# A change to a kernel

A Trainium2 kernel in raw Bass for eight cores. Each change is traced through the code before it is run; then its result is given, and at the end why.

## The inputs

The reference program's inputs, by name, type and shape, before any split over the cores:

~~~text
L0_attn_x: float32 [2, 1024, 128]
L0_attn_W_qkv: float32 [128, 384]
L0_attn_b_qkv: float32 [384]
L0_attn_W_proj: float32 [128, 128]
L0_attn_b_proj: float32 [128]
L0_ffn_gate_w: float32 [128, 16]
L0_ffn_gate_b: float32 [16]
L0_ffn_shared_wg: float32 [128, 64]
L0_ffn_shared_wu: float32 [128, 64]
L0_ffn_shared_wd: float32 [64, 128]
L0_ffn_experts_wg: float32 [16, 128, 64]
L0_ffn_experts_wu: float32 [16, 128, 64]
L0_ffn_experts_wd: float32 [16, 64, 128]
~~~

## The kernel

This version passes the check below. Parts that the changes do not touch are left out, as marked.

~~~python
from contextlib import ExitStack
import numpy as np
from concourse import mybir
F32 = mybir.dt.float32
F32R = mybir.dt.float32r
BF16 = mybir.dt.bfloat16
ALU = mybir.AluOpType
ACT = mybir.ActivationFunctionType
AX_X = mybir.AxisListType.X
CORES = 8
P = 128
B, T, C = 2, 1024, 128
H = 16
DH = C // H
E = 16
I = 64
NCH = E // 2
N = NCH + 1
EPS = 1e-5
SHARING = CORES // B
OWN = T // SHARING
NT = T // P
NI = OWN // P
SLAB = 512
NS = T // SLAB
TPS = SLAB // P
BANK = 512
# ... lines 28 to 39 stand in the diff
def slopes():
    start = 2.0 ** (-(2.0 ** -(np.log2(H) - 3)))
    return np.array([start * start ** i for i in range(H)], np.float32)
# ... lines 43 to 51 left out
def key_columns(core):
    pos = order_of(core)
    at = np.concatenate([pos[:SLAB], pos[:OWN], pos[SLAB:]])
# ... lines 55 to 57 left out
def key_column(p, s, i):
    if p == 1:
        return AGAIN + OWN + s * P
    return (AGAIN if s < NI and i == 0 else 0) + s * P
def positions(core):
    sl = slopes().astype(np.float64)
    pos = order_of(core)
    first = pos[:OWN].min()
# ... lines 66 to 82 stand in the diff
    d = np.abs(np.arange(P)[:, None] - np.arange(P)[None, :])
    table = -0.5 * sl[None, :, None] * d[:, None, :]
    sel = np.zeros((SEL, NCH, 2, I), bf)
# ... lines 86 to 93 left out
EARLY = {"identity": P, "gate_w": E, "gate_b": E}
# ... lines 95 to 97 left out
def lay_out(w):
    early = {"identity": np.eye(P, dtype=np.float32), "gate_w": w["gate_w"], "gate_b": np.tile(w["gate_b"], (P, 1))}
    late = {
        "w_q": w["W_qkv"][:, :C], "w_k": w["W_qkv"][:, C:2 * C], "w_v": w["W_qkv"][:, 2 * C:], "w_proj": w["W_proj"],
        "b_q": np.tile(w["b_qkv"][:C], (P, 1)), "b_k": w["b_qkv"][C:2 * C].reshape(C, 1),
        "b_v": np.tile(w["b_qkv"][2 * C:], (P, 1)), "b_proj": np.tile(w["b_proj"], (P, 1)),
# ... lines 104 to 114 left out
def columns(array, widths):
    views, at = [], 0
# ... lines 117 to 125 left out
DEPTH2 = 4
RING = 4
HID = 3
# ... lines 129 to 137 stand in the diff
    with ExitStack() as ctx:
        def sem(name):
            return ctx.enter_context(nc.semaphore(name))
        def sb(name, cols, dt=F32):
            return ctx.enter_context(nc.sbuf_tensor(name, [P, cols], dt))[:, :]
# ... lines 143 to 146 left out
        ident, gate_w, gate_b = columns(early, EARLY)
# ... lines 148 to 167 left out
        silu = [silu_all[:, k * SLAB:(k + 1) * SLAB] for k in range(HID)]
        hid = [hid_all[:, k * SLAB:(k + 1) * SLAB] for k in range(HID)]
        gated = [sb(f"gated{k}", SLAB) for k in range(2)]
        hid_parts = [[sb(f"hidden_{k}{c}", SLAB, F32R) for c in range(RING)] for k in ("high", "low")]
# ... lines 172 to 191 stand in the diff
        recip = sb("recip", NI * NG * GH).rearrange("p (g i j) -> p g i j", g=NG, i=NI)
        junk = silu_all[:, 0:2 * SLAB].rearrange("p (n t) -> p n t", n=2)
        y_sb = gated[0].rearrange("p (n t) -> p n t", n=2)
        y_first = hid_all[:, 0:NG * NI * GH * DV].rearrange("p (g i j k) -> p g i j k", g=NG, i=NI, j=GH)
# ... lines 196 to 200 left out
        ps = ctx.enter_context(nc.psum_tensor("psum", [P, 8 * BANK], F32))
        bank = [ps[:, b * BANK:(b + 1) * BANK] for b in range(8)]
        gate_ps, up_ps, wt_ps, aux_ps, shared_ps, out_ps = bank[0:2], bank[2:4], bank[4], bank[5], bank[6], bank[7]
        tile_ps, score_ps, acc_ps = bank[0:2], bank[2:4], (bank[4], bank[7])
        yt_ps, mx_ps = aux_ps[:, 0:NI * GH * JW], bank[6][:, 0:OWN]
# ... lines 206 to 208 left out
        early_s, late_s, select_s, ident_bf_s = sem("early"), sem("late"), sem("select"), sem("identity_bf_in")
        raw_s = [sem(f"raw_weights_{k}") for k in range(4)]
        rows_init_s, zeros_s = sem("rows_init"), sem("zeros")
# ... lines 212 to 216 left out
        v_zeros_s, v_more_zeros_s, v_ones_s = sem("v_zeros"), sem("v_more_zeros"), sem("v_ones")
        class Norm:
            def __init__(self, nth, nth_low, tile, tiles, bank_, turned, turned_low, loaded=None):
                self.nth, self.nth_low, self.tile, self.tiles, self.loaded = nth, nth_low, tile, tiles, loaded
                cols = slice(tiles.start * P, tiles.stop * P)
# ... lines 222 to 226 left out
        class Ffn:
            def __init__(self, name, ns, width, norms):
# ... lines 229 to 231 left out
                (self.logits_s, self.z_s, self.tanh_s, self.link_s, self.chosen_s, self.split_s, self.parts_s,
                 self.wt_ps_s, self.wt_s, self.gate_s, self.silu_s, self.up_s, self.gated_s, self.w_s, self.hid_s,
                 self.high_s, self.low_s, self.down_s, self.sum_s, self.turned_s, self.half_s, self.x_s) = (
                    sem(f"{name}_{k}") for k in (
# ... lines 236 to 240 left out
        norm1 = [Norm(s, s, s * TPS, tiles_of(s), (aux_ps, out_ps)[s], xT[0], xT[1], x_in_s[s]) for s in range(NS)]
        norm2 = [Norm(NS + s, None, NT + s * TPS, tiles_of(s), aux_ps, xT2, None) for s in range(NS)]
        norm3 = Norm(2 * NS, NS, 2 * NT, range(NI), aux_ps, xT[0], xT[1])
# ... lines 244 to 257 stand in the diff
        x_bias_s, proj_turned_s, proj_yt_s, proj_s, x_proj_s = (
            sem("x_bias"), sem("proj_turned"), sem("proj_yT"), sem("proj"), sem("x_proj"))
        store_s = sem("store")
        def piece(raw, w, at, size, rows=P):
            return raw, w[0][0:rows, at:at + size], w[1][0:rows, at:at + size]
        PIECES = [piece(raw_gu[:, 0:GU_FIRST], w_gu, 0, GU_FIRST), piece(raw_sd, w_dn, NCH * C, C, I),
                  piece(raw_dn, w_dn, 0, NCH * C), piece(raw_gu[:, GU_FIRST:], w_gu, GU_FIRST, GU - GU_FIRST)]
# ... lines 265 to 272 stand in the diff
            return up_ps[e % 2] if F is ffn1 else bank[e % DEPTH2][:, OWN:2 * OWN]
        def weights_of(F, e):
            return wt_ps if F is ffn1 else (wt_ps, aux_ps)[e % 2][:, 0:OWN]
# ... lines 276 to 289 left out
        def split_hidden(eng, F, n, done):
            rows = rows_of(n % N)
            eng.wait_ge(F.high_s, n + 1)
            eng.tensor_tensor(hid_parts[1][n % RING][rows, 0:F.width], hid[n % HID][rows, 0:F.width],
                              hid_parts[0][n % RING][rows, 0:F.width].bitcast(F32), ALU.subtract).then_inc(done, 1)
        with nc.Block() as block:
            @block.sync
            def _(sp):
                def load_decay(g):
                    at = g % DECAYS * GH
# ... lines 300 to 318 stand in the diff
                sp.dma_start(raw_gu[:, 0:GU_FIRST], d["gate_up"][:, 0:GU_FIRST]).then_inc(raw_s[0], 16)
                sp.dma_start(ident_bf, d["identity_bf"]).then_inc(ident_bf_s, 16)
                sp.dma_start(select[0:SEL], d["select"]).then_inc(select_s, 16)
                sp.dma_start(raw_sd, d["shared_down"]).then_inc(raw_s[1], 16)
                sp.dma_start(raw_dn, d["down"]).then_inc(raw_s[2], 16)
                sp.dma_start(raw_gu[:, GU_FIRST:], d["gate_up"][:, GU_FIRST:]).then_inc(raw_s[3], 16)
# ... lines 325 to 331 stand in the diff
                    load_decay(g)
                for g in range(NG):
                    load_group(0, g)
                for g in range(NG):
                    load_group(1, g)
                    if g < DECAYS:
                        sp.wait_ge(tile_free_s, (g + 1) * SLABS_TILES)
# ... lines 339 to 343 left out
            def _(pool):
# ... lines 345 to 360 left out
                def split_query():
                    q = q_all.rearrange("p (t c) -> p t c", c=COPIES)
                    pool.wait_ge(q_full_s, 1)
                    pool.wait_ge(rows_init_s, 32)
                    pool.tensor_copy(q[:, :, 0:3:2].bitcast(F32R),
                                     q_full.unsqueeze(2).to_broadcast([P, OWN, 2])).then_inc(q_high_s, 1)
                    pool.wait_ge(q_high_s, 1)
# ... lines 368 to 382 stand in the diff
                    pool.tensor_copy(high.bitcast(F32R), tops).then_inc(top_link_s, 1)
                    pool.wait_ge(top_link_s, G + 1)
                    pool.tensor_tensor(low, tops, high, ALU.subtract).then_inc(top_parts_s, 1)
# ... lines 386 to 396 stand in the diff
                    pool.memset(decay_all[:, n * quarter:(n + 1) * quarter], 0.0).then_inc(zeros_s, 1)
                def scale_first(g):
# ... lines 399 to 413 left out
                                   ALU.subtract).then_inc(gate_low_s, 1)
                inverse_deviation(norm1[1])
# ... lines 416 to 422 stand in the diff
                for n in range(NS * N - 1):
                    if n == 12:
                        inverse_deviation(norm2[0])
                        minus_mean(0)
                    split_hidden(pool, ffn1, n, ffn1.low_s)
                    if n == 4:
                        pool.wait_ge(v_zeros_s, 1)
                        pool.wait_ge(v_more_zeros_s, 1)
                        pool.memset(v_heads[:, :, :, DH:DV], 1.0).then_inc(v_ones_s, 1)
                    if n == 5:
                        pool.wait_ge(late_s, 16)
                        pool.tensor_scalar(b_q, b_q, SCALE, None, ALU.mult)
                        pool.tensor_scalar(w_q, w_q, SCALE, None, ALU.mult).then_inc(scaled_q_s, 1)
                    if n == 15:
# ... lines 437 to 462 stand in the diff
                        delta(G + 1 - NG)
                inverse_deviation(norm3)
                for n in range(N - 1):
                    split_hidden(pool, ffn2, n, ffn2.low_s)
            @block.scalar
            def _(act):
# ... lines 469 to 475 left out
                def normalise(s):
                    L = norm2[s]
# ... lines 478 to 489 left out
                def silu_of(F, n):
                    s, c = divmod(n, N)
                    rows = rows_of(c)
# ... lines 493 to 500 left out
                def hidden_high(F, n):
                    rows = rows_of(n % N)
# ... lines 503 to 505 left out
                    act.activation(hid_parts[0][n % RING][rows, 0:F.width], hid[n % HID][rows, 0:F.width],
                                   ACT.Copy).then_inc(F.high_s, 1)
                def sum_out(F, s):
                    act.wait_ge(F.down_s, (s + 1) * N)
                    if s > 0:
                        act.wait_ge(F.turned_s, s)
                    act.activation(out_sb[:, 0:F.width], out_ps[:, 0:F.width], ACT.Copy).then_inc(F.sum_s, 1)
                def keys_high(s):
                    act.wait_ge(k_ps_s, s + 1)
                    if s > 0:
# ... lines 516 to 535 stand in the diff
                        act.wait_ge(y_turned_s, G - 1)
                    act.activation(y_sb[:, G % 2], acc_ps[G % 2][:, 0:OWN], ACT.Copy).then_inc(y_s, 1)
                def factors(g):
                    act.wait_ge(delta_s, g + 1)
                    b = slice(g * SLABS_TILES, (g + 1) * SLABS_TILES)
                    act.activation(factor[:, b], factor[:, b], ACT.Exp).then_inc(factor_s, 1)
# ... lines 542 to 556 left out
                for n in range(NS * N):
# ... lines 558 to 565 left out
                    if n == 14:
                        turned(norm2[0])
# ... lines 568 to 575 stand in the diff
                maxima(0)
                keys_high(1)
# ... lines 578 to 586 stand in the diff
                sums(LAST - 1)
                act.activation(small[:, 1:2], small[:, 0:1], ACT.Silu)
                act.wait_ge(proj_turned_s, 1)
                act.activation(yT, gate_ps[0][:, 0:OWN], ACT.Copy).then_inc(proj_yt_s, 1)
# ... lines 591 to 601 left out
            def _(dve):
                def moments(L):
                    tile_stats(L)
                    mean_var(L)
                def tile_stats(L):
                    if L.loaded is not None:
                        dve.wait_ge(L.loaded, 16)
                    for n in L.tiles:
                        ins = dve.bn_stats(stats[:, 6 * n:6 * (n + 1)], x[:, n])
                    ins.then_inc(stats_s, 1)
                def mean_var(L):
                    dve.wait_ge(stats_s, L.nth + 1)
                    for n in L.tiles:
                        ins = dve.bn_aggr(mv[:, n], stats[:, 6 * n:6 * (n + 1)])
# ... lines 616 to 631 left out
                def route(F, s):
# ... lines 633 to 636 left out
                    for n in range(t.start, t.stop):
                        ins = dve.max(top8[:, n], sig[:, n, 0:E])
# ... lines 639 to 657 left out
                def hidden_of(F, n):
                    s, c = divmod(n, N)
                    rows, e = rows_of(c), n - s - 1
                    to = hid[n % HID][rows, 0:F.width]
# ... lines 662 to 679 left out
                def update(F, s):
                    dve.wait_ge(F.half_s, s + 1)
                    dve.wait_ge(F.turned_s, s + 1)
                    t = F.tiles[s]
                    dve.tensor_tensor(x[:, t], shared_ps[:, 0:F.width].rearrange("p (n c) -> p n c", n=F.tps), x[:, t],
                                      ALU.add).then_inc(F.x_s, 1)
                def keys_low(s):
                    high, low = k_parts
                    dve.wait_ge(k_high_s, s + 1)
                    dve.scalar_tensor_tensor(low, aux_ps, b_k, high, ALU.add,
                                             ALU.subtract).then_inc(k_low_s, 1)
                def query():
                    dve.wait_ge(q_ps_s, 1)
                    dve.wait_ge(scaled_q_s, 1)
# ... lines 694 to 703 stand in the diff
                    dve.tensor_tensor(
                        v_heads[:, s * TPS:(s + 1) * TPS, :, 0:DH],
                        aux_ps.rearrange("p (t h k) -> p t h k", t=TPS, h=H),
                        b_v.rearrange("p (h k) -> p h k", h=H).unsqueeze(1).to_broadcast([P, TPS, H, DH]),
                        ALU.add).then_inc(v_done_s, 1)
                def tile(b):
                    G, r = divmod(b, SLABS_TILES)
                    p, g = divmod(G, NG)
                    j, i = divmod(r, NI)
                    dve.wait_ge(tile_s, b + 1)
                    if p == 1:
                        dve.tensor_reduce(top[:, b:b + 1], tile_ps[b % 2], AX_X, ALU.max).then_inc(tile_free_s, 1)
                        return
                    if r == 0:
                        dve.wait_ge(decay_s[g % DECAYS], 16 * (g // DECAYS + 1))
                    if b >= 2:
                        dve.wait_ge(tile_free_s, b - 1)
# ... lines 721 to 731 stand in the diff
                    turned_ = yt_ps.rearrange("p (i j k) -> p i j k", i=NI, j=GH)[:, :, :, 0:DV]
                    if p == 0:
# ... lines 734 to 736 left out
                    dve.tensor_tensor(y_both[:, g % 2], turned_, y_first[:, g], ALU.add).then_inc(y_read_s, 1)
                    dve.wait_ge(y_read_s, G + 1)
                    dve.reciprocal(recip[:, g], y_both[:, g % 2, :, :, DH]).then_inc(recip_s, 1)
                    dve.wait_ge(recip_s, g + 1)
                    dve.tensor_tensor(
# ... lines 742 to 748 stand in the diff
                for L in norm1:
                    normalise(L)
# ... lines 751 to 761 left out
                for n in range(NS * N):
# ... lines 763 to 768 left out
                    if n == 11:
                        update(ffn1, 0)
                        dve.wait_ge(ffn1.x_s, 1)
                        moments(norm2[0])
                    if n == 15:
# ... lines 774 to 795 stand in the diff
                        dve.tensor_tensor(xs, xs, b_proj.unsqueeze(1).to_broadcast([P, NI, C]),
                                          ALU.add).then_inc(x_bias_s, 1)
                for G in range(LAST - 3, LAST):
# ... lines 799 to 801 left out
                dve.tensor_tensor(x[:, 0:NI], gate_ps[1][:, 0:OWN].rearrange("p (n c) -> p n c", n=NI), x[:, 0:NI],
                                  ALU.add).then_inc(x_proj_s, 1)
# ... lines 804 to 821 left out
            def _(pe):
                def turn(L):
                    for k, n in enumerate(L.tiles):
                        pe.wait_ge(xn_s, L.tile + k + 1)
                        ins = pe.transpose(L.ps[:, k * P:(k + 1) * P], x_n[:, n], ident)
                    ins.then_inc(xn_ps_s, 1)
                def logits(F, s):
                    pe.wait_ge(xt_low_s, F.norms[s].nth_low + 1)
                    to = logits_of(F, s)
                    for k in range(F.tps):
                        cols = slice((s * F.tps + k) * P, (s * F.tps + k + 1) * P)
                        pe.matmul(to[:, k].rearrange("p w e -> p (w e)"), xT[0][:, cols], w_gate, start=True,
                                  stop=False, skip_group_check=True)
                        ins = pe.matmul(to[:, k, 0], xT[1][:, cols], w_gate[:, 0:E], start=False, stop=True,
                                        skip_group_check=True)
                    ins.then_inc(F.logits_s, 1)
                def turn_weights(F, s):
# ... lines 839 to 841 left out
                    for n in range(F.tiles[s].start, F.tiles[s].stop):
                        ins = pe.transpose(aux_ps[0:3 * E].bitcast(BF16)[:, n * P:(n + 1) * P],
                                           wts_parts[:, n].rearrange("p k e -> p (k e)"), ident_bf)
                    ins.then_inc(F.wt_ps_s, 1)
                def product(F, out, at, s):
                    for k, (a, b) in enumerate(PARTS2):
                        ins = pe.matmul(out, w_gu[a][:, at:at + P], xT[b][:, F.cols[s]], start=(k == 0), stop=(k == 2))
# ... lines 849 to 887 left out
                def down(F, n):
# ... lines 889 to 895 left out
                    for k, (a, b) in enumerate(PARTS2):
# ... lines 897 to 900 left out
                        ins = pe.matmul(out_ps[:, 0:F.width], w_dn[a][rows, at:at + C],
# ... lines 902 to 904 left out
                def turn_sum(F, s):
# ... lines 906 to 911 left out
                    for k in range(F.tps):
                        ins = pe.transpose(shared_ps[:, k * P:(k + 1) * P], out_sb[:, k * P:(k + 1) * P], ident)
                    ins.then_inc(F.turned_s, 1)
                def keep_clock(bank_, times):
                    for _ in range(times):
                        pe.matmul(bank_, w_gu[0][:, 0:P], xT[0][:, T - SLAB:], start=True, stop=True)
# ... lines 918 to 937 left out
                def keys(s):
                    pe.matmul(aux_ps, w_k, xT2[:, s * SLAB:(s + 1) * SLAB], start=True, stop=True).then_inc(k_ps_s, 1)
                def query():
                    for i in range(NI):
                        ins = pe.matmul(shared_ps[:, i * P:(i + 1) * P], xT2[:, i * P:(i + 1) * P], w_q,
# ... lines 943 to 956 stand in the diff
                        ins = pe.matmul(aux_ps[:, n * P:(n + 1) * P], xT2[:, at:at + P], w_v, start=True, stop=True)
                    ins.then_inc(v_s, 1)
                def before(n):
                    if n == 11:
                        turn_sum(ffn1, 0)
                    if n == 14:
                        pe.wait_ge(ffn1.wt_s, NS)
                        turn(norm2[0])
# ... lines 965 to 973 stand in the diff
                        keys(0)
                        pe.wait_ge(ffn1.x_s, 1)
                        query()
                def tile(b):
                    G, r = divmod(b, SLABS_TILES)
                    p, g = divmod(G, NG)
# ... lines 980 to 1024 stand in the diff
                    p, g = divmod(G, NG)
                    if w == 0:
                        pe.wait_ge(v_done_s, 1)
                        pe.wait_ge(ffn1.hid_s, NS * N)
                    if G == 1 and s == 0:
                        pe.wait_ge(ffn1.sum_s, NS)
                    if p == 1 and g == 0 and s == 0:
                        pe.wait_ge(v_done_s, 2)
                    if p == 0 and s < NI:
                        pe.wait_ge(decayed_s, g * NI + s + 1)
                    else:
                        pe.wait_ge(exp_s, exps_of(w))
# ... lines 1037 to 1044 stand in the diff
                    pe.wait_ge(y_s, G + 1)
                    if G == 0:
                        pe.wait_ge(v_done_s, NS)
                    else:
                        pe.wait_ge(y_read_s, G)
                    for i in range(NI):
                        ins = pe.transpose(yt_ps[:, i * P:(i + 1) * P], y_sb[:, G % 2, i * P:(i + 1) * P], ident)
                    ins.then_inc(y_turned_s, 1)
# ... lines 1053 to 1064 left out
                pe.wait_ge(ident_bf_s, 16)
                pe.wait_ge(select_s, 16)
                gate_up(ffn1, 2)
# ... lines 1068 to 1109 stand in the diff
                keep_clock(score_ps[1], 4)
                pe.wait_ge(y_out_s, NG)
                for i in range(NI):
                    ins = pe.transpose(gate_ps[0][:, i * P:(i + 1) * P], y[:, i], ident)
                ins.then_inc(proj_turned_s, 1)
                pe.wait_ge(proj_yt_s, 1)
                for i in range(NI):
                    ins = pe.matmul(gate_ps[1][:, i * P:(i + 1) * P], yT[:, i * P:(i + 1) * P], w_proj,
# ... lines 1118 to 1156 left out
~~~

## The check

Each version is built for the chip and then run in the instruction-level simulator with its race detector on. The run must end, and the outputs must be finite and agree with the reference within bounds. A version can fail by a data race, a semaphore race, a deadlock, NaN or inf, wrong values, a read of memory that it has not written, or a refusal by the build. The simulator fills memory that was never written with NaN and refuses most reads of bytes that still belong to an earlier tile.

## Change 1, to the kernel above

~~~diff
--- before.py
+++ after.py
@@ -28,12 +28,14 @@
 GH = 4
 NG = H // GH
 JW = 32
-VW = JW
+VW = 16
 DV = DH + 1
+VT = H * VW + JW - VW
 COPIES = 4
 STAGED = 2
 FIXED = COPIES - 1
 KEYS = T + OWN
+RAW = T + SLAB
 AGAIN = SLAB
 SEL = 96
 SCALE = float(DH) ** -0.5
@@ -66,17 +68,18 @@
     at, block = key_columns(core)
     mine = pos[block * P] // P
     coef = (at // P < mine) + 0.5 * (at // P == mine)
-    k_fixed = np.zeros((GH, DH, KEYS), np.float32)
+    staged = np.concatenate([np.arange(SLAB + OWN), np.arange(T, RAW)])
+    k_fixed = np.zeros((GH, DH, RAW), np.float32)
     k_fixed[:, 0:2] = -1
-    k_fixed[:, 2:4] = coef * (at - first)
-    k_fixed[:, 4:6] = coef
+    k_fixed[:, 2:4, staged] = coef * (at - first)
+    k_fixed[:, 4:6, staged] = coef
     since = (pos[:OWN] - first).reshape(NI, P).T
     q_all = np.zeros((P, NI, H, DH, COPIES), np.float32)
     for n, part in enumerate(two_parts(sl)):
         q_all[:, :, :, 2 + n, FIXED] = part
     for n, part in enumerate(two_parts(-sl * since[:, :, None])):
         q_all[:, :, :, 4 + n, FIXED] = part
-    return {"q_all": q_all.reshape(P, -1), "k_fixed": k_fixed.reshape(GH * DH, KEYS)}
+    return {"q_all": q_all.reshape(P, -1), "k_fixed": k_fixed.reshape(GH * DH, RAW)}
 def tables():
     bf = mybir.dt.np(BF16)
     sl = slopes().astype(np.float64)
@@ -129,9 +132,8 @@
 SLABS_TILES = GH * NI
 PAIR = 2
 UNITS = GH * TPS // PAIR
-LEAD = 13
-PV_LAG = 2
-SLOTS = 3
+LEAD = 16
+SLOTS = 4
 DECAYS = 2
 LAST = NS * NG
 def build_program(nc, d, x_in, x_out):
@@ -172,20 +174,21 @@
         out_sb = sb("out_sum", SLAB)
         xT2 = sb("xT2", T)
         k_parts = [sb(f"keys_{k}", SLAB) for k in ("high", "low")]
-        raw_rows = sb("raw_rows", STAGED * KEYS).rearrange("p (g t) -> p g t", g=STAGED)
+        raw_rows = sb("raw_rows", STAGED * RAW).rearrange("p (g t) -> p g t", g=STAGED)
         k_rows = sb("k_rows", NG * KEYS, F32R).rearrange("p (g t) -> p g t", g=NG)
         q_full = sb("q_full", OWN)
         q_all = sb("q_all", OWN * COPIES)
         q_blocks = q_all.rearrange("p (i g r) -> p i g r", i=NI, g=NG)
-        q_plain = sb("q_plain", NG * OWN, F32R).rearrange("p (g t) -> p g t", g=NG)
-        q_less_top = [sb(f"q_less_top{k}", OWN, F32R) for k in range(2)]
-        v = sb("v", NT * H * VW)
-        v_heads = v.rearrange("p (t h k) -> p t h k", t=NT, h=H)
+        q_heads = sb("q_heads", NG * GH * OWN, F32R).rearrange("p (g j t) -> p g j t", g=NG, j=GH)
+        q_turned = sb("q_turned", NG * OWN).rearrange("p (g t) -> p g t", g=NG)
+        v = sb("v", NT * VT)
+        v_tiles = v.rearrange("p (t k) -> p t k", t=NT)
+        v_heads = v_tiles[:, :, 0:H * VW].rearrange("p t (h k) -> p t h k", h=H)
         decay_all = sb("decay", DECAYS * GH * (P + SLAB))
         decay = decay_all.rearrange("p (h t) -> p h t", h=DECAYS * GH)
         decay_exp = sb("decay_exp", H * P).rearrange("p (h t) -> p h t", h=H)
-        probs_all = sb("probs", SLOTS * GH * PAIR * OWN)
-        probs = probs_all.rearrange("p (w j s t) -> p w j s t", w=SLOTS, j=GH, s=PAIR)
+        probs_all = sb("probs", SLOTS * GH * OWN)
+        probs = probs_all.rearrange("p (w j t) -> p w j t", w=SLOTS, j=GH)
         top = sb("top", LAST * SLABS_TILES)
         factor = sb("factor", NG * SLABS_TILES)
         y_both = sb("y_both", 2 * NI * GH * DV).rearrange("p (g i j k) -> p g i j k", g=2, i=NI, j=GH)
@@ -244,14 +247,15 @@
         ffn1, ffn2 = Ffn("ffn1", NS, SLAB, norm1), Ffn("ffn2", 1, OWN, [norm3])
         k_ps_s, k_high_s, k_low_s = sem("keys_psum"), sem("keys_high"), sem("keys_low")
         q_ps_s, q_full_s, q_high_s, q_low_s = sem("q_psum"), sem("q_done"), sem("q_high"), sem("q_low")
-        q_turned_s, q_plain_s = sem("q_turned"), [sem(f"q_plain_{k}") for k in range(2)]
+        q_zeros_s, q_turned_s, q_copied_s = sem("q_zeros"), sem("q_turned"), sem("q_copied")
+        first_act_s, first_dve_s, q_heads_s = sem("first_heads_act"), sem("first_heads_dve"), sem("q_heads")
         v_s, v_done_s = sem("v_psum"), sem("v_sbuf")
         shift_link_s, shift_s, scaled_q_s = sem("shift_link"), sem("shift"), sem("q_weights_scaled")
         rows_s = [[sem(f"rows_{s}_{g}") for g in range(NG)] for s in range(NS)]
         rows_done_s = [sem(f"rows_rounded_{s}") for s in range(NS)]
         tile_s, tile_free_s, merged_s = sem("tile"), sem("tile_free"), sem("merged")
         top_link_s, top_parts_s = sem("top_link"), sem("top_parts_done")
-        top_turned_s, top_rows_s = sem("top_turned"), sem("top_rows")
+        top_turned_s, top_copied_s, top_rows_s = sem("top_turned"), sem("top_copied"), sem("top_rows")
         score_s, exp_s, decayed_s, pv_s = sem("scores"), sem("exp"), sem("decayed"), sem("pv")
         y_s, y_turned_s, y_read_s, scaled_s = sem("y"), sem("y_turned"), sem("y_read"), sem("y_scaled")
         delta_s, factor_s, recip_s, y_out_s = sem("delta"), sem("factor_exp"), sem("recip_done"), sem("y_out")
@@ -265,8 +269,7 @@
         def rows_of_head(j):
             return slice(j * JW, (j + 1) * JW)
         def exps_of(w):
-            G, s = divmod(w, TPS)
-            return G * UNITS + (s // PAIR + 1) * GH
+            return PAIR * (w + 1)
         def gate_of(F, e):
             return gate_ps[e % 2] if F is ffn1 else bank[e % DEPTH2][:, 0:OWN]
         def up_of(F, e):
@@ -300,19 +303,18 @@
                     sp.dma_start(decay[:, at:at + GH, 2 * P:3 * P],
                                  d["decay"].rearrange("p (h t) -> p h t", h=H)[:, g * GH:(g + 1) * GH]
                                  ).then_inc(decay_s[g % DECAYS], 16)
-                def load_rows(s, g, copy, part, to, start, size):
-                    rows = raw_rows[copy::COPIES, g % STAGED, to:to + size]
-                    source = k_parts[part][g * JW:(g + 1) * JW, start:start + size]
-                    sp.dma_start(rows, source).then_inc(rows_s[s][g], 16)
+                def load_rows(s, g, copy, part):
+                    times = 2 if s == 0 else 1
+                    rows = raw_rows[copy::COPIES, g % STAGED, s * T:s * T + times * SLAB]
+                    source = k_parts[part][g * JW:(g + 1) * JW].unsqueeze(1).to_broadcast([JW, times, SLAB])
+                    sp.dma_start(rows.rearrange("p (n t) -> p n t", n=times), source).then_inc(rows_s[s][g], 16)
                 def load_group(s, g):
                     if g >= STAGED:
                         sp.wait_ge(rows_done_s[s], g - STAGED + 1)
                     for copy in range(FIXED):
                         part = 0 if copy < 2 else 1
                         sp.wait_ge((k_high_s, k_low_s)[part], s + 1)
-                        load_rows(s, g, copy, part, 0 if s == 0 else AGAIN + OWN, 0, SLAB)
-                        if s == 0:
-                            load_rows(s, g, copy, part, AGAIN, 0, OWN)
+                        load_rows(s, g, copy, part)
                 sp.dma_start(x[:, 0:TPS], x_in[:, 0:TPS]).then_inc(x_in_s[0], 16)
                 sp.dma_start(early, d["early"]).then_inc(early_s, 16)
                 sp.dma_start(x[:, TPS:], x_in[:, TPS:]).then_inc(x_in_s[1], 16)
@@ -325,7 +327,7 @@
                 sp.dma_start(late, d["late"]).then_inc(late_s, 16)
                 sp.dma_start(q_all, d["q_all"]).then_inc(rows_init_s, 16)
                 sp.dma_start(raw_rows[FIXED::COPIES],
-                             d["k_fixed"].unsqueeze(1).to_broadcast([GH * DH, STAGED, KEYS])).then_inc(rows_init_s, 16)
+                             d["k_fixed"].unsqueeze(1).to_broadcast([GH * DH, STAGED, RAW])).then_inc(rows_init_s, 16)
                 sp.dma_start(decay_exp, d["decay_exp"].rearrange("p (h t) -> p h t", h=H)).then_inc(decay_exp_s, 16)
                 sp.wait_ge(zeros_s, 4)
                 for g in range(DECAYS):
@@ -368,15 +370,30 @@
                     pool.tensor_tensor(q[:, :, 1], q_full, q[:, :, 0], ALU.subtract).then_inc(q_low_s, 1)
                 def round_rows(s, g):
                     cols = slice(0, SLAB + OWN) if s == 0 else slice(SLAB + OWN, KEYS)
+                    size = cols.stop - cols.start
                     pool.wait_ge(rows_init_s, 32)
-                    pool.wait_ge(rows_s[s][g], 16 * FIXED * (2 if s == 0 else 1))
-                    pool.tensor_copy(k_rows[:, g, cols], raw_rows[:, g % STAGED, cols]).then_inc(rows_done_s[s], 1)
+                    pool.wait_ge(rows_s[s][g], 16 * FIXED)
+                    pool.tensor_copy(k_rows[:, g, cols],
+                                     raw_rows[:, g % STAGED, s * T:s * T + size]).then_inc(rows_done_s[s], 1)
+                def heads_of(g, done, before):
+                    for j in range(GH):
+                        rows = rows_of_head(j)
+                        pool.wait_ge(done, before + j)
+                        pool.tensor_copy(q_heads[rows, g, j], q_turned[rows, g]).then_inc(done, 1)
+                def plain_heads(g):
+                    pool.wait_ge(q_copied_s, g)
+                    heads_of(g, q_heads_s, (g - 1) * GH)
+                    pool.wait_ge(q_heads_s, g * GH)
+                def heads_less_top(G):
+                    pool.wait_ge(top_copied_s, G + 1)
+                    heads_of(G % NG, top_rows_s, G * GH)
+                    pool.wait_ge(top_rows_s, (G + 1) * GH)
                 def split_maxima(G):
                     p, g = divmod(G, NG)
                     if p == 0:
                         pool.wait_ge(tile_free_s, (G + 1) * SLABS_TILES)
                     else:
-                        pool.wait_ge(merged_s, 2 * (G - NG) + 2)
+                        pool.wait_ge(merged_s, G - NG + 1)
                     heads = q_blocks[:, :, g].rearrange("p i (j r) -> p i j r", j=GH)
                     high, low = heads[:, :, :, FIXED], heads[:, :, :, COPIES + FIXED]
                     tops = top[:, G * SLABS_TILES:(G + 1) * SLABS_TILES].rearrange("p (j i) -> p i j", j=GH)
@@ -386,11 +403,11 @@
                 def own_tile(g, s):
                     w = g * TPS + s
                     pool.wait_ge(exp_s, exps_of(w))
-                    block_ = probs[:, w // PAIR % SLOTS, :, s, s * P:(s + 1) * P]
+                    block_ = probs[:, w % SLOTS, :, s * P:(s + 1) * P]
                     pool.tensor_tensor(block_, block_, decay_exp[:, g * GH:(g + 1) * GH], ALU.mult).then_inc(decayed_s, 1)
                 def delta(g):
                     b0, b1 = (slice(n * SLABS_TILES, (n + 1) * SLABS_TILES) for n in (g, NG + g))
-                    pool.wait_ge(merged_s, 2 * g + 2)
+                    pool.wait_ge(merged_s, g + 1)
                     pool.tensor_tensor(factor[:, b0], top[:, b0], top[:, b1], ALU.subtract).then_inc(delta_s, 1)
                 def zeros(n):
                     quarter = DECAYS * GH * (P + SLAB) // 4
@@ -416,7 +433,7 @@
                 weights_low(0)
                 weights_low(1)
                 zeros(3)
-                half = NT * H * VW // 2
+                half = NT * VT // 2
                 pool.memset(v[:, half:], 0.0).then_inc(v_more_zeros_s, 1)
                 split_weights(pool, ffn1, 0)
                 weights_low(2)
@@ -437,26 +454,36 @@
                         split_query()
                     if n == 4:
                         split_weights(pool, ffn1, 1)
+                    if n in (6, 7, 8, 9):
+                        pool.memset(q_heads[:, n - 6].bitcast(F32), 0.0).then_inc(q_zeros_s, 1)
+                pool.wait_ge(q_zeros_s, NG)
                 round_rows(0, 0)
                 round_rows(0, 1)
+                plain_heads(1)
                 inverse_deviation(norm2[1])
                 minus_mean(1)
+                round_rows(0, 2)
+                plain_heads(2)
                 pool.wait_ge(decay_exp_s, 16)
-                round_rows(0, 2)
                 split_maxima(0)
+                heads_less_top(0)
+                plain_heads(3)
                 for G in range(LAST):
                     p, g = divmod(G, NG)
                     if p == 0:
                         own_tile(g, 0)
+                    if G + 1 < LAST:
+                        split_maxima(G + 1)
+                    if p == 0:
                         own_tile(g, 1)
+                    if G + 1 < LAST:
+                        heads_less_top(G + 1)
                     if G == 0:
                         round_rows(0, 3)
                     elif G < NG:
                         round_rows(1, G - 1)
                     elif G == NG:
                         round_rows(1, NG - 1)
-                    if G + 1 < LAST:
-                        split_maxima(G + 1)
                     if p == 1:
                         scale_first(g)
                     if G + 1 >= NG and G + 1 < LAST:
@@ -516,20 +543,33 @@
                         for g in range(NG):
                             act.wait_ge(rows_s[0][g], 16 * FIXED * 2)
                     act.activation(k_parts[0].bitcast(F32R), aux_ps, ACT.Identity, bias=b_k).then_inc(k_high_s, 1)
-                def plain_query(half):
-                    act.wait_ge(q_turned_s, half + 1)
-                    act.activation(q_plain[:, 2 * half:2 * half + 2], gate_ps[half].rearrange("p (g t) -> p g t", g=2),
-                                   ACT.Copy).then_inc(q_plain_s[half], 1)
+                def first_heads():
+                    act.wait_ge(q_zeros_s, NG)
+                    act.wait_ge(q_turned_s, 1)
+                    for j in range(2):
+                        rows = rows_of_head(j)
+                        act.activation(q_heads[rows, 0, j], score_ps[0][rows, 0:OWN], ACT.Copy).then_inc(first_act_s, 1)
+                def query_out(g):
+                    act.wait_ge(q_turned_s, g // 2 + 1)
+                    act.wait_ge(first_dve_s, 2)
+                    act.activation(q_turned[:, g], score_ps[g // 2][:, g % 2 * OWN:(g % 2 + 1) * OWN],
+                                   ACT.Copy).then_inc(q_copied_s, 1)
                 def maxima(G):
                     act.wait_ge(top_turned_s, G + 1)
-                    act.activation(q_less_top[G % 2], mx_ps, ACT.Copy).then_inc(top_rows_s, 1)
+                    if G == 0:
+                        act.wait_ge(q_heads_s, 2 * GH)
+                    elif G < NG:
+                        act.wait_ge(q_heads_s, G * GH)
+                    else:
+                        act.wait_ge(top_rows_s, (G - NG + 1) * GH)
+                    act.activation(q_turned[:, G % NG], mx_ps, ACT.Copy).then_inc(top_copied_s, 1)
                 def exp(u):
-                    w, j = divmod(u, GH)
+                    w, pair = divmod(u, PAIR)
                     if w >= SLOTS:
-                        act.wait_ge(pv_s, PAIR * (w - SLOTS + 1))
+                        act.wait_ge(pv_s, w - SLOTS + 1)
                     act.wait_ge(score_s, u + 1)
-                    act.activation(probs[:, w % SLOTS, j],
-                                   score_ps[u % 2].rearrange("p (s t) -> p s t", s=PAIR), ACT.Exp).then_inc(exp_s, 1)
+                    act.activation(probs[:, w % SLOTS, 2 * pair:2 * pair + 2],
+                                   score_ps[u % 2].rearrange("p (j t) -> p j t", j=2), ACT.Exp).then_inc(exp_s, 1)
                 def sums(G):
                     act.wait_ge(pv_s, (G + 1) * TPS)
                     if G >= 2:
@@ -568,8 +608,11 @@
                     hidden_high(ffn1, n)
                     if n == 14:
                         keys_high(0)
-                plain_query(0)
+                first_heads()
                 sum_out(ffn1, 1)
+                query_out(1)
+                query_out(2)
+                query_out(3)
                 act.activation(small[:, 1:2], small[:, 0:1], ACT.Exp)
                 normalise(1)
                 turned(norm2[1])
@@ -578,9 +621,9 @@
                 for G in range(LAST):
                     for k in range(UNITS):
                         exp(G * UNITS + k)
-                        if k == 3 and G > 0:
+                        if k == 4 and G > 0:
                             sums(G - 1)
-                        if k == 6 and G + 1 < LAST:
+                        if k == 5 and G + 1 < LAST:
                             maxima(G + 1)
                         if k == 1 and G >= NG:
                             factors(G - NG)
@@ -694,10 +737,12 @@
                     dve.tensor_tensor(q_full.rearrange("p (i c) -> p i c", i=NI),
                                       shared_ps[:, 0:OWN].rearrange("p (i c) -> p i c", i=NI),
                                       b_q.unsqueeze(1).to_broadcast([P, NI, C]), ALU.add).then_inc(q_full_s, 1)
-                def plain_query(half):
-                    dve.wait_ge(q_turned_s, half + 1)
-                    dve.tensor_copy(q_plain[:, 2 * half:2 * half + 2], gate_ps[half].rearrange("p (g t) -> p g t", g=2)
-                                    ).then_inc(q_plain_s[half], 1)
+                def first_heads():
+                    dve.wait_ge(q_zeros_s, NG)
+                    dve.wait_ge(q_turned_s, 1)
+                    for j in range(2, GH):
+                        rows = rows_of_head(j)
+                        dve.tensor_copy(q_heads[rows, 0, j], score_ps[0][rows, 0:OWN]).then_inc(first_dve_s, 1)
                 def values(s):
                     dve.wait_ge(v_s, s + 1)
                     dve.wait_ge(v_ones_s, 1)
@@ -721,11 +766,11 @@
                     table = decay[:, g % DECAYS * GH + j, i * P:i * P + SLAB]
                     dve.tensor_tensor_reduce(junk[:, b % 2], tile_ps[b % 2], table, 1.0, -3.0e38, ALU.add, ALU.max,
                                              top[:, b:b + 1]).then_inc(tile_free_s, 1)
-                def merge(hh):
-                    half = SLABS_TILES // 2
-                    b0, b1 = slice((hh - 2 * NG) * half, (hh - 2 * NG + 1) * half), slice(hh * half, (hh + 1) * half)
+                def merge(G):
+                    b0, b1 = (slice(n * SLABS_TILES, (n + 1) * SLABS_TILES) for n in (G - NG, G))
                     dve.wait_ge(tile_free_s, b1.stop)
-                    dve.tensor_tensor(top[:, b1], top[:, b1], top[:, b0], ALU.max).then_inc(merged_s, 1)
+                    dve.scalar_tensor_tensor(top[:, b1], top[:, b1], 0.0, top[:, b0],
+                                             ALU.max, ALU.add).then_inc(merged_s, 1)
                 def sums_of(G):
                     p, g = divmod(G, NG)
                     dve.wait_ge(y_turned_s, G + 1)
@@ -742,7 +787,7 @@
                         y[:, :, g * GH * DH:(g + 1) * GH * DH].rearrange("p i (j k) -> p i j k", j=GH),
                         y_both[:, g % 2, :, :, 0:DH], recip[:, g].unsqueeze(3).to_broadcast([P, NI, GH, DH]),
                         ALU.mult).then_inc(y_out_s, 1)
-                dve.memset(v[:, 0:NT * H * VW // 2], 0.0).then_inc(v_zeros_s, 1)
+                dve.memset(v[:, 0:NT * VT // 2], 0.0).then_inc(v_zeros_s, 1)
                 dve.memset(wT, 0.0).then_inc(wt_zero_s, 1)
                 for L in norm1:
                     moments(L)
@@ -774,22 +819,24 @@
                         keys_low(0)
                         query()
                 split_hidden(dve, ffn1, NS * N - 1, last_hidden_low_s)
-                dve.wait_ge(late_s, 16)
-                values(0)
-                plain_query(1)
-                update(ffn1, 1)
-                dve.wait_ge(ffn1.x_s, 2)
-                moments(norm2[1])
+                first_heads()
                 for b in range(LAST * SLABS_TILES):
                     tile(b)
-                    if b == 7:
+                    if b == 1:
+                        dve.wait_ge(late_s, 16)
+                        values(0)
+                    if b == 3:
+                        update(ffn1, 1)
+                        dve.wait_ge(ffn1.x_s, 2)
+                        moments(norm2[1])
+                    if b == 11:
                         keys_low(1)
-                    if b == 14:
+                    if b == 16:
                         values(1)
                     G, r = divmod(b, SLABS_TILES)
-                    if G >= NG and (r + 1) % (SLABS_TILES // 2) == 0:
-                        merge(2 * G + r // (SLABS_TILES // 2))
-                    if r == 4 and G >= 3:
+                    if G >= NG and r == SLABS_TILES - 1:
+                        merge(G)
+                    if r == SLABS_TILES - 1 and G >= 3:
                         sums_of(G - 3)
                     if b == NG * SLABS_TILES + 2:
                         xs = x[:, 0:NI]
@@ -943,14 +990,17 @@
                                         start=True, stop=True)
                     ins.then_inc(q_ps_s, 1)
                 def turn_query(n):
-                    if n == NS * N - 1:
+                    if n == NS * N - 2:
                         pe.wait_ge(q_low_s, 1)
-                        pe.wait_ge(ffn1.silu_s, NS * N)
+                        pe.wait_ge(ffn1.gated_s, NS * NCH)
                         for half in range(2):
                             for k in range(2 * NI):
                                 g, i = 2 * half + k // NI, k % NI
-                                ins = pe.transpose(gate_ps[half][:, k * P:(k + 1) * P], q_blocks[:, i, g], ident)
+                                ins = pe.transpose(score_ps[half][:, k * P:(k + 1) * P], q_blocks[:, i, g], ident)
                             ins.then_inc(q_turned_s, 1)
+                    else:
+                        pe.wait_ge(k_low_s, 1)
+                        values(0)
                 def values(s):
                     for n in range(TPS):
                         at = (s * TPS + n) * P
@@ -965,9 +1015,6 @@
                 def beside(n):
                     if n == 6:
                         turn_weights(ffn1, 1)
-                    if n == 17:
-                        pe.wait_ge(k_low_s, 1)
-                        values(0)
                     if n == 14:
                         pe.wait_ge(scaled_q_s, 1)
                         pe.wait_ge(xt_s, norm2[0].nth + 1)
@@ -980,45 +1027,50 @@
                     j, i = divmod(r, NI)
                     if r == 0:
                         pe.wait_ge(rows_done_s[p], g + 1)
-                    if b < 2:
-                        pe.wait_ge(q_plain_s[0], 1)
-                        pe.wait_ge(q_plain_s[1], 1)
-                    else:
+                    if b == 0:
+                        pe.wait_ge(ffn1.silu_s, NS * N)
+                    if b < 2 * NI:
+                        pe.wait_ge(first_act_s, j + 1)
+                    elif G == 0:
+                        pe.wait_ge(first_dve_s, j - 1)
+                    elif p == 0:
+                        pe.wait_ge(q_heads_s, (g - 1) * GH + j + 1)
+                    if b >= 2:
                         pe.wait_ge(tile_free_s, b - 1)
                     at = key_column(1, 0, i) if p == 1 else OWN if i == 0 else 0
-                    pe.matmul(tile_ps[b % 2], q_plain[rows_of_head(j), g, i * P:(i + 1) * P],
-                              k_rows[rows_of_head(j), g, at:at + SLAB], start=True, stop=True).then_inc(tile_s, 1)
+                    pe.matmul(tile_ps[b % 2], q_heads[:, g, j, i * P:(i + 1) * P],
+                              k_rows[:, g, at:at + SLAB], start=True, stop=True).then_inc(tile_s, 1)
                 def turn_maxima(G):
                     if G == 0:
                         pe.wait_ge(ffn1.x_s, NS)
                     else:
-                        pe.wait_ge(top_rows_s, G)
+                        pe.wait_ge(top_copied_s, G)
                     pe.wait_ge(top_parts_s, G + 1)
                     for i in range(NI):
                         ins = pe.transpose(mx_ps[:, i * P:(i + 1) * P], q_blocks[:, i, G % NG], ident)
                     ins.then_inc(top_turned_s, 1)
                 def scores(u):
-                    w, j = divmod(u, GH)
-                    G, pair = divmod(w, TPS // PAIR)
+                    w, pair = divmod(u, PAIR)
+                    G, s = divmod(w, TPS)
                     p, g = divmod(G, NG)
-                    rows = rows_of_head(j)
-                    if u < 2:
-                        pe.wait_ge(ffn1.gated_s, NS * NCH)
+                    heads = slice(2 * pair, 2 * pair + 2)
+                    if u == 0:
+                        pe.wait_ge(first_dve_s, 2)
+                        pe.wait_ge(q_copied_s, NG - 1)
+                    elif u >= 2:
+                        pe.wait_ge(exp_s, u - 1)
+                    if s == 0:
+                        pe.wait_ge(top_rows_s, G * GH + 2 * pair + 2)
+                    if p == 0 and s < NI:
+                        to = score_ps[u % 2].rearrange("p (j t) -> p j t", j=2)
+                        for i in range(NI):
+                            at, cols = key_column(p, s, i), slice(i * P, (i + 1) * P)
+                            ins = pe.matmul(to[:, :, cols], k_rows[:, g, at:at + P], q_heads[:, g, heads, cols],
+                                            start=True, stop=True)
                     else:
-                        pe.wait_ge(exp_s, u - 1)
-                    if u % UNITS == 0:
-                        pe.wait_ge(top_rows_s, G + 1)
-                    for k in range(PAIR):
-                        s = PAIR * pair + k
-                        to = score_ps[u % 2][:, k * OWN:(k + 1) * OWN]
-                        if p == 0 and s < NI:
-                            for i in range(NI):
-                                at = key_column(p, s, i)
-                                ins = pe.matmul(to[:, i * P:(i + 1) * P], k_rows[rows, g, at:at + P],
-                                                q_less_top[G % 2][rows, i * P:(i + 1) * P], start=True, stop=True)
-                        else:
-                            at = key_column(p, s, 0)
-                            ins = pe.matmul(to, k_rows[rows, g, at:at + P], q_less_top[G % 2][rows], start=True, stop=True)
+                        at = key_column(p, s, 0)
+                        ins = pe.matmul(score_ps[u % 2], k_rows[:, g, at:at + P],
+                                        q_heads[:, g, heads].rearrange("p j t -> p (j t)"), start=True, stop=True)
                     ins.then_inc(score_s, 1)
                 def pv(w):
                     G, s = divmod(w, TPS)
@@ -1037,8 +1089,9 @@
                     if s == 0 and G >= 2:
                         pe.wait_ge(y_s, G - 1)
                     for j in range(GH):
-                        ins = pe.matmul(acc_ps[G % 2][j * JW:(j + 1) * JW, 0:OWN], v_heads[:, p * TPS + s, g * GH + j],
-                                        probs[:, w // PAIR % SLOTS, j, s % PAIR], start=(s == 0), stop=(s == TPS - 1),
+                        at = (g * GH + j) * VW
+                        ins = pe.matmul(acc_ps[G % 2][j * JW:(j + 1) * JW, 0:OWN], v_tiles[:, p * TPS + s, at:at + JW],
+                                        probs[:, w % SLOTS, j], start=(s == 0), stop=(s == TPS - 1),
                                         skip_group_check=True)
                     ins.then_inc(pv_s, 1)
                 def turn_sums(G):
@@ -1068,42 +1121,42 @@
                 pe.wait_ge(ffn1.z_s, NS)
                 turn_weights(ffn1, 0)
                 chunks(ffn1, before, beside, turn_query)
+                pe.wait_ge(ffn1.hid_s, NS * N)
+                tile(0)
+                tile(1)
                 turn_sum(ffn1, 1)
-                pe.wait_ge(ffn1.gated_s, NS * NCH)
-                keep_clock(score_ps[1], 2)
-                for b in range(6):
+                for b in range(2, 9):
                     tile(b)
-                    if b > 0:
-                        keep_clock(acc_ps[1], 1)
+                    keep_clock(acc_ps[0], 1)
                 pe.wait_ge(v_done_s, 1)
                 turn(norm2[1])
-                tile(6)
-                tile(7)
-                keep_clock(acc_ps[1], 1)
+                tile(9)
                 pe.wait_ge(xt_s, norm2[1].nth + 1)
                 keys(1)
-                tile(8)
                 turn_maxima(0)
-                tile(9)
-                done = 10
+                for b in range(10, 13):
+                    tile(b)
+                    keep_clock(acc_ps[0], 1)
+                done = 13
                 for G in range(LAST):
                     for k in range(UNITS):
                         u = G * UNITS + k
                         scores(u)
-                        ahead = min(u + LEAD + 1, 10 + 3 * u // 2, LAST * SLABS_TILES)
+                        ahead = min(u + LEAD + 1, 14 + 3 * u // 2, LAST * SLABS_TILES)
                         for b in range(done, ahead):
                             tile(b)
                         done = max(done, ahead)
                         if u == 3:
                             pe.wait_ge(k_low_s, NS)
                             values(1)
-                        if k % 2 == 1 and u // 2 >= PV_LAG:
-                            pv(u // 2 - PV_LAG)
-                        if k == 6 and G + 1 < LAST:
+                        if k % 4 == 3 and u > 3:
+                            pv(u // 2 - 3)
+                            pv(u // 2 - 2)
+                        if k == 4 and G + 1 < LAST:
                             turn_maxima(G + 1)
-                        if k == 5 and G > 0:
+                        if k == 6 and G > 0:
                             turn_sums(G - 1)
-                for w in range(LAST * TPS - PV_LAG, LAST * TPS):
+                for w in range(LAST * TPS - 2, LAST * TPS):
                     pv(w)
                 turn_sums(LAST - 1)
                 pe.wait_ge(exp_s, LAST * UNITS)
~~~

### Trace

1. The hunks in order.
 - Constants: `VW` 32→16, new `VT` = 16·16+16 = 272, `RAW` = 1024+512 = 1536; `KEYS` = 1280.
 - `positions`: `k_fixed` becomes [32, 1536], filled through `staged`.
 - `LEAD` 16, `SLOTS` 4, `PV_LAG` gone.
 - Buffers: `raw_rows`, `q_heads`, `q_turned`, `v`, `v_tiles`, `probs`.
 - Semaphores: `q_zeros_s`, `q_copied_s`, `first_act_s`, `first_dve_s`, `q_heads_s`, `top_copied_s`.
 - SP: one repeated load per copy.
 - Pool: `heads_of`, zeros, `own_tile`, order of the main loop.
 - ACT: `first_heads`, `query_out`, `maxima`, `exp`.
 - DVE: `first_heads`, `merge`, order of tiles.
 - PE: query turned into `score_ps`, 128-row products, `pv`, schedule.

2. Staging columns. `np.concatenate` gives 768 + 512 = 1280 indices, equal to `KEYS`, so `coef` fits. Slab 0 fills raw 0..1023 as two copies of 512; `round_rows(0, g)` reads 0..767. Key order is `pos[:512]`, `pos[:256]`, `pos[512:]`: columns 512..767 hold the first 256 keys, as the second copy does. Slab 1 fills 1024..1535 and `round_rows(1, g)` reads 1024..1535 into 768..1279. Both sides match. The row wait is `16 * FIXED` = 48 for three DMAs.

3. Does `keys_high` on ACT still wait for the old count? The printed context keeps
 `act.wait_ge(rows_s[0][g], 16 * FIXED * 2)` under `if s > 0`, looping over `range(NG)`. Before the change, `load_group(0, g)` issued three `load_rows` with size SLAB and three more under `if s == 0`, 6·16 = 96 = 16·3·2. After it, `load_group` calls `load_rows(s, g, copy, part)` once per copy, and that makes a single `sp.dma_start(...).then_inc(rows_s[s][g], 16)`. Three copies give 48. `rows_s[0][g]` is created per (s, g), so slab 1 adds to `rows_s[1][g]`, not to this one. The wait wants 96.

4. Is that line perhaps altered by the hunk around it? The hunk begins at old line 516, new 543, and shows `for g in range(NG):` and the wait as context, with leading spaces, so both remain. The only other user of `rows_s[0][g]` in the printed text is the Pool wait in `round_rows`. Could a left-out line increment it? The omitted SP lines 339 to 343 follow `load_group(1, g)`, at the end of the SP block. In the passing kernel the Pool wait for the same semaphore was `16 * FIXED * (2 if s == 0 else 1)`, so 96 was the full count from the six printed DMAs. The count now reaches 48, and nothing printed carries it on.

5. Does the wait execute? ACT calls `keys_high(1)` just after `maxima(0)` in the printed context. With s = 1 the branch `if s > 0` is taken, and g = 0 blocks at 48 < 96. ACT's stream stops there.
 - `k_high_s` stays at 1, so SP's `load_group(1, 0)` waits for `k_high_s` ≥ 2 for ever.
 - The exps follow in ACT's program, so `exp_s` stays 0; PE stops at `scores(2)`, which needs `exp_s` ≥ 1.
 - DVE stops at `keys_low(1)`, which needs `k_high_s` ≥ 2.

 Nothing else can release ACT.

6. Does anything earlier stop or race before that? `first_heads` on ACT needs `q_zeros_s` ≥ 4. Pool adds four at n = 6..9 in a loop whose header is left out, with n == 4 before it. `q_turned_s` ≥ 1 comes from PE at n = NS·N−2 = 16, after `gated_s` ≥ 16. The else branch covers the other n at which `turn_query` is called; its callers are left out. `query_out(1)` needs `first_dve_s` ≥ 2, from DVE after its `split_hidden` of `ffn1`. DVE does not wait on ACT's later work there.

7. `maxima(0)`: `top_turned_s` ≥ 1 needs `turn_maxima(0)`, behind `top_parts_s` ≥ 1, `tile_free_s` ≥ 8 and `ffn1.x_s` ≥ 2. DVE's tiles 0..7 need `tile_s`, and `tile(2)` and `tile(3)` need `first_act_s` ≥ 2. `tile(4)`..`tile(7)` need `first_dve_s` 1 and 2. Tile 8 has G = 1 and needs `q_heads_s` ≥ 1, from `plain_heads(1)` after `q_copied_s` ≥ 1. `q_heads_s` ≥ 8 in `maxima(0)` comes from `plain_heads(2)`, which stands before `split_maxima(0)`. This path advances to `keys_high(1)`.

8. PSUM on that path. `score_ps[0]` is read by ACT in rows 0..63 and by DVE in rows 64..127, columns 0..255. The Trainium skill's PSUM page puts a collision at bank × 32-partition quadrant; quadrants 0, 1 and 2, 3 are disjoint. `query_out(1)` reads all quadrants of the bank after `first_dve_s` ≥ 2, so DVE has finished. `scores(0)` overwrites that bank after `first_dve_s` ≥ 2 and `q_copied_s` ≥ 3. Tiles 0 and 1 write banks 0 and 1: `hid_s` ≥ 18 and `silu_s` ≥ 18 clear the gate readers. No race is met.

9. Values. `v_tiles[..., at:at + 32]` for head 15 covers 240..271, inside 272. Other heads read the next head's 16 columns into accumulator rows 16..31 of the head. `DV` = 17 is larger than `VW` = 16. `v_heads[:, :, :, DH:DV]` uses `DH` = C // H = 128 / 16 = 8, so `DV` = 9 and the ones column fits. Rows 16..31 are not in the `0:DV` that `sums_of` reads.

10. Space. `q_plain` (1024) and `q_less_top` (512) leave, `q_heads` (4096) and `q_turned` (1024) come: +3584 columns. `raw_rows` +512; `v` 4096→2176, −1920; `probs` 3·4·2·256 = 6144→4096, −2048. The sum is +128 columns, 512 bytes, and the total cannot be formed from the printed lines.

11. Weighing. The fault in steps 3 to 5 does not depend on timing: six DMAs became three, Pool's wait was halved, and ACT's `16 * FIXED * 2` was not. The steps before it show nothing that would be reported first. The forecast is that ACT never leaves `keys_high(1)`, with PE, DVE, SP and Pool held behind it.

Verdict before the run: it deadlocks (chance of passing: 3 in 100).

### Result

The version deadlocked.

~~~text
DeadlockException: Deadlock detected!
simulate(): machine quiescent with 16 timeline(s) still parked — deadlock:
  Core 0: ACT is stuck at I-630 (EventSemaphore, just before kernel.py:545): rows_0_0 (Sem197) is 48 and must be >= 96. Everything found on this core that adds to it has run; SP I-73 (DMACopy, kernel.py:310) is the last in program order.
  Core 0: PL is stuck at I-292 (TensorTensor, kernel.py:407): exp (Sem216) is 0 and must be >= 2. ACT I-634 (Activation, kernel.py:571) would add 1, but comes 3 instructions after I-630, where ACT is stuck; 63 more instructions would add to i
~~~

## Trying a fix

Steps 3 to 5 found this fault. The message's rows_0_0 at 48 against 96 is ACT's `16 * FIXED * 2` in `keys_high(1)`, with SP's three row DMAs all run; PL at exp 0 of 2 is held behind it. The printed message is cut off after that. The wait has to ask for `16 * FIXED`, as `round_rows` does.

~~~diff
--- before.py
+++ after.py
@@ -542,5 +542,5 @@
                     if s > 0:
                         for g in range(NG):
-                            act.wait_ge(rows_s[0][g], 16 * FIXED * 2)
+                            act.wait_ge(rows_s[0][g], 16 * FIXED)
                     act.activation(k_parts[0].bitcast(F32R), aux_ps, ACT.Identity, bias=b_k).then_inc(k_high_s, 1)
                 def first_heads():
~~~

Each `rows_s[0][g]` ends at 48, so the wait passes once all slab 0 reads of `k_parts` have landed. The fourth group's load needs `rows_done_s[0]` at 2, from Pool's `round_rows(0, 1)`, which needs nothing of `keys_high(1)`. The main loop of scores, probabilities, `q_heads` rewrites and maxima has not run yet under the new schedule, so a race or deadlock hidden there is the main risk; the patch itself adds no bytes. Chance of passing: 77 in 100.

The patched version passed the check.

The run confirms that the fault is cured and that the rest of the new schedule passes; it was not run on a chip. The new wait takes the full count, so nothing is given up. In the forecast, "has not run yet" is false in part: Pool stood in `own_tile(0, 0)`, so it had finished `heads_less_top(0)` and ACT's `maxima(0)` had run. The exps had not, since `exp_s` was 0. No other printed wait keeps the old count.

## Why change 1 failed

The rule comes from the code and the message: a wait above the sum of all increments never ends. Before the change six DMAs per group matched ACT's `16 * FIXED * 2`, which kept `keys_high(1)` from overwriting the high part while a slab 0 load still read it. The full count of three DMAs gives the same protection. A chip would be harmed too (not run): the Trainium skill's hang page names unsatisfiable semaphore waits as a usual cause of hangs.

The trace in hindsight. The forecast before the run was right, and steps 3 to 5 decided it.

Step 5 is false where it says that PE stops at `scores(2)`. DVE stands in `keys_low(1)` after its tile 11, so `tile_free_s` stays at 12. For u = 1 the PE loop issues `tile(14)`, which needs `tile_free_s` ≥ 13, and it stands before `scores(2)`. PE is held either way.

Step 9 is false where it says "`DV` = 17 is larger than `VW` = 16"; its later sentence gives the right value, 9. Step 7 leaves out that tiles 0 and 1 need `first_act_s` ≥ 1.

Step 6 is false where it calls Pool's loop header left out: `for n in range(NS * N - 1):` is printed, and it covers n = 6..9. The lines of `chunks` that call `turn_query` are indeed left out. The first result settles that doubt for core 0, where ACT got past `first_heads` and `maxima(0)`, and the passing run settles it for the whole check.

To carry over. When a change merges or removes DMAs that add to a semaphore, recompute its final count and compare it with every wait on it on every engine, including a wait that guards the reuse of the DMAs' source buffer.
